# A change to a kernel

A Trainium2 kernel in raw Bass. Each change is traced through the code before it is run; then its result is given, and at the end why.

## The inputs

The reference program's inputs, by name, type and shape:

~~~text
L0_attn_x: float32 [8, 512, 128]
L0_attn_qkv_w: float32 [384, 128]
L0_attn_out_w: float32 [128, 128]
L0_attn_hex_w: float32 [6, 128]
L0_attn_hamming_lambda_logit: float32 []
L0_attn_q6_w: float32 [6, 128]
L0_attn_transforms: float32 [7, 6, 6]
L0_attn_transform_weights: float32 [16, 7]
L0_attn_scale_logit: float32 []
L0_attn_sips_alpha: float32 [1]
L0_attn_sips_beta: float32 [1]
L0_ffn_W_r: float32 [128, 128]
L0_ffn_W_k: float32 [128, 128]
L0_ffn_W_v: float32 [128, 128]
L0_ffn_mu_r: float32 [128]
L0_ffn_mu_k: float32 [128]
~~~

## The kernel

This version passes the check below. Parts that the changes do not touch are left out, as marked.

~~~python
from contextlib import ExitStack
import concourse.bass as bass
from concourse import mybir
from concourse.alu_op_type import AluOpType as ALU
ACT = mybir.ActivationFunctionType
AX = mybir.AxisListType
F32 = mybir.dt.float32
BF16 = mybir.dt.bfloat16
DVE0_ONES = 1
DVE0_TWMAX = 7
DVE0_FEATURES = 8
DVE0_QK = 10
# ... lines 13 to 19 left out
P = 128
LEVELS = 3
# ... lines 22 to 25 left out
HALF_PAIRS = 9
PAIRS = 2 * HALF_PAIRS
LAST_OF_GROUP = [1, 1, 3, 3, 5, 5, 7, 7, 8]
PAIR_BUFFERS = 9
SQUARE = 64
PSUM_PAIRS = 3
BIAS_LAG = 1
EXP_LAG = 3
VALUES_STEPS = [6, 8, 9, 9, 9, 10, 10, 14, 14, 17, 17, 17, 19, 19, 19, 21, 22, 22]
SUMS_STEPS = (15, 5)
Q, K, J, G = range(4)
PREP_UNITS = {0: ["xT2"], 2: ["q2"], 4: ["k2"], 5: ["F2"], 9: ["G2"]}
X_LOAD = 10
# ... lines 39 to 46 stand in the diff
        return SECOND_UNITS.get(t, [])
    return (PREP_UNITS.get(t, []) if prep else []) + (VALUES_UNITS.get(t, []) if values else []) \
        + (POST_UNITS.get(t, []) if post else [])
def period_uses(post, prep, values):
    return [use for t in range(PAIRS) for use in units_at(t, post, prep, values)]
def n_is(n, value):
    return isinstance(n, int) and n == value
class Side:
# ... lines 55 to 63 left out
    def of(uses, act):
        return sum((u in ACT_UNITS) == act for u in uses)
    def start(self, b, act):
        if isinstance(b, int) and b < 1:
            return 0 if b < 0 else self.of(self.uses(-1), act)
        if isinstance(b, int) and b >= self.last:
# ... lines 70 to 77 stand in the diff
    def through(self, b, use):
        act = use in ACT_UNITS
        uses = self.uses(b)
        return self.start(b, act) + self.of(uses[:uses.index(use) + 1], act)
    def before(self, b, use):
        n = self.uses(b).index(use)
        if n:
            last = self.uses(b)[n - 1]
            return last in ACT_UNITS, self.through(b, last)
# ... lines 87 to 90 left out
def build(nc, x, qkv_w, out_w, hex_w, lam_logit, q6_w, transforms, transform_weights, scale_logit,
          alpha, beta, w_r, w_k, w_v, mu_r, mu_k, out):
    B, T, D = x.shape
# ... lines 94 to 96 left out
    JB = T // P
# ... lines 98 to 105 left out
    side_units = Side(B)
    with ExitStack() as ctx:
        def sb(name, shape, dt=F32):
            return ctx.enter_context(nc.sbuf_tensor(name, shape, dt))
        def sem(name):
            return ctx.enter_context(nc.semaphore(name))
        raw = ctx.enter_context(nc.psum_tensor("raw", [P, PSUM_PAIRS, 1024], F32))
        side_bank = ctx.enter_context(nc.psum_tensor("side_bank", [P, 512], F32))
        sums = ctx.enter_context(nc.psum_tensor("sums", [P, 512], F32))
# ... lines 115 to 120 left out
        w_k_mix = [sb(f"w_k_mix{n}", [P, P]) for n in range(2)]
# ... lines 122 to 137 left out
        shift_col = sb("shift_col", [P, LEVELS, 1], BF16)
        shift_f = sb("shift_f", [P, 2])
        minus_half = sb("minus_half", [P, JB])
        q_stack = [sb(f"q_stack{n}", [QK_ROWS, H * T], BF16) for n in range(2)]
        k_stack = [sb(f"k_stack{n}", [QK_ROWS, H * T], BF16) for n in range(2)]
        i_stack = [sb(f"i_stack{n}", [BIAS_ROWS, H * T], BF16) for n in range(2)]
# ... lines 144 to 149 stand in the diff
        ones = probs[:, 7, 1, :]
        ones_rows = probs[0:H, 6].rearrange("p u i -> p (u i)").bitcast(BF16)[:, 0:LEVELS * T]
        shift_row = probs[0:1, 5].rearrange("p u i -> p (u i)").bitcast(BF16)[:, 0:LEVELS * T] \
            .rearrange("p (l i) -> p l i", l=LEVELS)
# ... lines 154 to 156 left out
        whole = sb("whole", [P, 4, T])
        parts = sb("parts", [P, 4, LEVELS, T], BF16)
# ... lines 159 to 167 left out
        x1 = sb("x1", [P, JB, D])
        attn = x1
        x1T = sb("x1T", [P, 1 + T])
# ... lines 171 to 173 left out
        final = sb("final", [P, JB, D])
# ... lines 175 to 184 left out
        s_pool0 = sem("pool_setup")
# ... lines 186 to 194 left out
        exp_done = sem("exp_done")
        mask_done, upper_done = sem("mask_done"), sem("upper_squares_masked")
# ... lines 197 to 201 left out
        act_freed = sem("act_freed")
        x_in, x_second_in = sem("x_in"), sem("x_second_in")
        hi_done, mid_done = [sem(f"hi_done{n}") for n in range(4)], [sem(f"mid_done{n}") for n in range(4)]
        rest_done, lo_done = [sem(f"rest_done{n}") for n in range(4)], [sem(f"lo_done{n}") for n in range(4)]
# ... lines 206 to 211 left out
        first_qk, first_g, second_in = sem("first_qk_in"), sem("first_g_in"), sem("second_in")
# ... lines 213 to 218 left out
        norm_done = sem("norm_done")
        kact_done = sem("kact_done")
        gate_done = sem("gate_done")
# ... lines 222 to 228 stand in the diff
            s = {"sums_T": 0, "attn_T": 1, "y": 2, "x1_T": 0, "kk": 1, "rr": 2, "kv": 0}[stage]
            return raw[:, s, 512 * half:512 * (half + 1)]
        passed = sem("passed")
        block = ctx.enter_context(nc.Block())
        def side_place(b, use):
            if use in ("q1", "k0"):
                u = "qk".index(use[0])
                return raw[:, 2, 512 * u:512 * (u + 1)]
            return side_bank[:]
        def pair_units(t):
            k, j = divmod(t, HALF_PAIRS)
            quad, p = 2 * k + j // 4, j % 4
            heads = [4 * quad + 2 * (p % 2) + u for u in range(2)]
# ... lines 242 to 249 left out
        def last_of_group(t):
            k, j = divmod(t, HALF_PAIRS)
            return k * HALF_PAIRS + LAST_OF_GROUP[j]
        def pair_probs(t):
            return probs[:, t % PAIR_BUFFERS]
        def lagged(b, t, lag):
            return (b, t - lag) if t >= lag else (b - 1, t - lag + PAIRS)
        def stand_alone(eng):
            eng.sem_inc(passed, 1)
        def to_dram(eng, kind, par):
            done = scr_in[kind]
            if kind == Q:
                eng.dma_start(q_rows[par].rearrange("l p i -> p l i"), parts[:, Q]).then_inc(done, 16)
            elif kind == K:
                eng.dma_start(k_rows[par][0:LEVELS].rearrange("l p i -> p l i"), parts[:, K]).then_inc(done, 16)
                eng.dma_start(k_rows[par][LEVELS:].rearrange("l p i -> p l i"),
                             parts[:, K, 0:LEVELS - 1]).then_inc(done, 16)
            elif kind == J:
                eng.dma_start(j_rows[par], parts[0:J_ROWS, J]).then_inc(done, 16)
            else:
                eng.dma_start(lattice_i[par].rearrange("l p i -> p l i"), parts[0:NB * H, G]).then_inc(done, 16)
                eng.dma_start(hamming_i[par].rearrange("l p i -> p l i"),
                             parts[HEX_I:HEX_I + NB, G]).then_inc(done, 16)
        def load_stack(eng, kind, par, ready, heads=(0, H)):
            first, n = heads[0] * T, (heads[1] - heads[0]) * T
            if kind in (Q, K) and heads[0] == 8:
                for copy in range(LEVELS):
                    levels = q_rows[par] if kind == Q else k_rows[par][copy:copy + LEVELS]
                    src = levels.rearrange("l (d h) i -> (l d) (h i)", h=H)
                    eng.dma_start((q_stack if kind == Q else k_stack)[par][copy:QK_ROWS:LEVELS, first:first + n],
                                 src[:, first:first + n]).then_inc(ready, 16)
            elif kind in (Q, K):
                rows = q_rows[par] if kind == Q else k_rows[par]
                level = rows[0:LEVELS].rearrange("l (d h) i -> (l d) (h i)", h=H)[:, first:first + n]
                copies = bass.AP(level.tensor, level.offset,
                                 [[H * T, QK_ROWS // LEVELS], [0 if kind == Q else P * T, LEVELS], [1, n]])
                eng.dma_start((q_stack if kind == Q else k_stack)[par][:, first:first + n], copies).then_inc(ready, 16)
            if kind == J:
                for at, row in ((0, 0), (LAT_ROWS, HEX_J)):
                    eng.dma_start(j_stack[par][at:at + LAT_ROWS, :],
                                 j_rows[par][row:row + LEVELS * NB].rearrange("p l i -> (p l) i")
                                 ).then_inc(ready, 16)
            if kind == G:
                load_lattice(eng, par, ready, heads)
                load_hamming(eng, par, ready, heads)
        def load_lattice(eng, par, ready, heads):
            first, n = heads[0] * T, (heads[1] - heads[0]) * T
            level = lattice_i[par].rearrange("l (e h) i -> (l e) (h i)", h=H)[:, first:first + n]
            if heads[0] == 8:
                for copy in range(LEVELS):
                    eng.dma_start(i_stack[par][copy:LAT_ROWS:LEVELS, first:first + n], level).then_inc(ready, 16)
# ... lines 301 to 309 stand in the diff
                              .broadcast_to([LEVELS * NB, n // T, T])).then_inc(ready, 16)
        @block.sync
        def _(sp):
# ... lines 313 to 315 left out
            for at, w in ((0, q6_w), (HEX_J, hex_w)):
                sp.dma_start(w_nat[at:at + LEVELS * NB, 7, :],
                             w.unsqueeze(0).broadcast_to([LEVELS, NB, D])).then_inc(s_wf, 16)
# ... lines 319 to 326 left out
            for n in range(2):
                sp.dma_start(i_stack[n][SHIFT_ROW:BIAS_ROWS, :],
                             ones_dram.rearrange("h (l i) -> l h i", l=LEVELS)).then_inc(s_const_rows, 16)
# ... lines 330 to 334 left out
            def load_stacks(n, par):
                if n == 1:
                    sp.wait_ge(first_qk, 16 * (STACK_DMAS[Q] + STACK_DMAS[K]))
                    sp.wait_ge(first_g, 16 * STACK_DMAS[G])
                    sp.wait_ge(second_in, 16 * (STACK_DMAS[Q] + STACK_DMAS[K] + STACK_DMAS[G]))
                else:
                    sp.wait_ge(raw_ready, PAIRS * (n - 1))
                    stand_alone(sp)
                for heads, kinds in (((0, 4), (Q, K, J, G)), ((4, 8), (Q, K, G)), ((8, H), (Q, K, G))):
                    if n == 1 and heads[0] == 8:
                        write_rows(2, 0, (Q, K))
                    for kind in kinds:
                        if kind == J and not (isinstance(n, int) and n == 1):
                            sp.wait_ge(bias_ready, PAIRS * (n - 1))
# ... lines 349 to 355 left out
                        elif not heads[0] and not (isinstance(n, int) and n == 1):
                            sp.wait_ge(head_in[kind], 16 * STACK_DMAS[kind] * (n - 1))
                            stand_alone(sp)
                        sp.wait_ge(scr_in[kind], 16 * SCR_DMAS[kind] * (n + 1))
                        part_in = stack_in if heads[0] == 8 or kind == J else quarter_in if heads[0] else head_in
                        load_stack(sp, kind, par, part_in[kind], heads)
            def first_stacks():
                for kind in (J, Q, K):
                    sp.wait_ge(lo_done[kind], 1)
                    to_dram(sp, kind, 0)
                for kind in (Q, K):
# ... lines 367 to 373 stand in the diff
                for kind in (Q, K, G):
                    load_stack(sp, kind, 0, stack_in[kind], (8, H))
                write_rows(1, 1, (K, J, G))
            def period(b, par, post, prep, load=True):
                if post:
                    sp.wait_ge(dve_freed, side_units.start(b, False))
                    stand_alone(sp)
# ... lines 381 to 385 left out
                if post and not load:
                    sp.wait_ge(dve_freed, side_units.through(b, "y"))
# ... lines 388 to 390 left out
            def store(n):
                sp.wait_ge(norm_done, 2 * (n + 1))
                stand_alone(sp)
                sp.dma_start(out[n].rearrange("(n p) c -> p n c", p=P), final[:]).then_inc(stored, 16)
# ... lines 395 to 402 left out
            for half, (_, bs, _) in enumerate(HALVES):
                sp.wait_ge(tail["final"], half + 1)
                sp.dma_start(out[B - 1].rearrange("(n p) c -> p n c", p=P)[:, bs], final[:, bs]).then_inc(stored, 16)
            sp.wait_ge(stored, 16 * (B + 1))
        @block.tensor
        def _(pe):
            def mm(o, lhsT, rhs, start=True, stop=True, **kw):
                return nc.tensor.matmul(o, lhsT, rhs, start=start, stop=stop, **kw)
            def scores(b, par, t):
# ... lines 412 to 425 left out
                if first and t < PSUM_PAIRS:
                    pe.wait_ge(s_dve0, DVE0_SHIFT if t else DVE0_VALUES)
                    if t == 2:
                        pe.wait_ge(act_freed, side_units.through(-1, "k0"))
                else:
                    pe.wait_ge(scores_done, PAIRS * b + t - PSUM_PAIRS + 1)
# ... lines 432 to 448 left out
            def biases(b, par, t):
                first = isinstance(b, int) and b == 0
                if t == 0:
                    pe.wait_ge(stack_in[J], 16 * LAST_DMAS[J] * (b + 1))
                if first and t == 0:
                    pe.wait_ge(first_g, 16 * STACK_DMAS[G])
# ... lines 455 to 461 left out
                pe.wait_ge(tanh_done, PAIRS * b + t + 1)
                if is_square(t):
                    for jb in range(JB):
                        for s in range(2):
                            heads = square_heads(t, s)
                            at = 4 * SQUARE * jb
                            queries = i_stack[par][:, heads[0] * T:(heads[3] + 1) * T] \
                                .rearrange("p (r i) -> p r i", r=4)[:, :, jb * P:jb * P + SQUARE]
                            last = mm(raw[SQUARE * s:SQUARE * (s + 1), t % PSUM_PAIRS, at:at + 4 * SQUARE],
                                      j_stack[par][:, jb * P:jb * P + SQUARE], queries)
                else:
                    for u, bank in enumerate(pair_units(t)):
                        for h, jb, at in bank:
                            n = T - jb * P - SQUARE
                            last = mm(raw[:, t % PSUM_PAIRS, 512 * u + at:512 * u + at + n],
                                      j_stack[par][:, jb * P:(jb + 1) * P],
                                      i_stack[par][:, (h + 1) * T - n:(h + 1) * T])
                last.then_inc(bias_ready, 1)
# ... lines 480 to 486 stand in the diff
                        pe.wait_ge(s_dve0, DVE0_END)
                if t == HALF_PAIRS or (t == 0 and not (isinstance(b, int) and b == 0)):
                    pe.wait_ge(sums_read, 2 * b + k)
# ... lines 490 to 495 stand in the diff
                                      square_values[par][:, jb, 4 * k + r, :], squares[:, at:at + SQUARE],
                                      start=False, stop=(jb == JB - 1), skip_group_check=True)
                    last.then_inc(pv_done, 1)
                    return
                first_pair = last_of_group(t) - 1
                blocks = [[(0, SQUARE, SQUARE, 224)], [(0, SQUARE + 224, SQUARE + 224, 224), (3, 3 * P + SQUARE, 0, SQUARE)],
                          [(1, P + SQUARE, P + SQUARE, T - P - SQUARE)], [(2, 2 * P + SQUARE, 0, P + SQUARE)]][p]
                for n, (jb, first, at, size) in enumerate(blocks):
                    for r in range(4):
                        last = mm(sums[32 * r:32 * r + 32, first:first + size], values[par][:, jb, 4 * (2 * k + s) + r, :],
# ... lines 506 to 518 left out
            def side(b, use):
# ... lines 520 to 522 left out
                if before:
                    pe.wait_ge(act_freed if before[0] else dve_freed, before[1])
                done = act_unit if use in ACT_UNITS else dve_unit
                if use in ("xT1", "xT2"):
                    if n_is(b, -1) and use == "xT2":
# ... lines 528 to 532 left out
                elif use in ("q1", "q2", "k0", "k1", "k2"):
                    pe.wait_ge(dve_freed, side_units.made(b + (2 if use[-1] == "2" else 1), "xT"))
                    last = mm(o, wqT[:] if use[0] == "q" else wkT[:], xT_of(b, use)[:])
                elif use in ("F1", "F2"):
# ... lines 537 to 544 stand in the diff
                    pe.wait_ge(sums_read, 2 * pv + 1 + k)
                    last = four_transposes(o, lambda n: sums_sb[:, k, n * P:(n + 1) * P])
                elif use == "aT":
                    pe.wait_ge(dve_freed, side_units.through(b, "oT1"))
                    last = four_transposes(o, lambda n: attn[:, n, :])
                elif use == "y":
                    pe.wait_ge(dve_freed, side_units.through(b, "aT"))
                    last = four(o, attnT, woT[:])
                elif use == "x1T":
                    pe.wait_ge(norm_done, 2 * pv + 1)
                    last = four_transposes(o, lambda n: x1[:, n, :])
                elif use == "kk":
                    pe.wait_ge(dve_freed, side_units.through(b, "x1T"))
                    mm(o, w_k_mix[0][:], x1T[:, 1:1 + T], stop=False)
                    last = mm(o, w_k_mix[1][:], x1T[:, 0:T], start=False)
                elif use == "rr":
                    pe.wait_ge(dve_freed, side_units.through(b, "x1T"))
# ... lines 562 to 602 left out
            def busy(n, bank=sums):
                for _ in range(n):
                    mm(bank[:, 0:P], ident[:], ident[:])
# ... lines 606 to 611 left out
            transposed(raw[:, 0], [w_nat[:, n, :] for n in (0, 1, 7, 2)]).then_inc(s_wT, 1)
            busy(4)
            pe.wait_ge(s_dve0, DVE0_FEATURES)
            side(-1, "F1")
            busy(3)
            pe.wait_ge(s_dve0, DVE0_TW)
            nc.tensor.transpose(raw[0:NT, 1, 0:H], tw[:], ident[0:H, 0:H]).then_inc(s_twT, 1)
            side(-1, "q1")
            pe.wait_ge(s_dve0, DVE0_TWT)
            for e in range(NB):
                last = mm(raw[0:NB, 1, 512 + e * H:512 + (e + 1) * H],
                          tr_sb[:].rearrange("t (d e) -> t d e", e=NB)[:, :, e], twT[:])
            last.then_inc(s_lat, 1)
# ... lines 625 to 631 stand in the diff
            side(-1, "v1")
            busy(12)
            side(-1, "xT2")
# ... lines 635 to 645 stand in the diff
                period(i, 1, True, True)
                period(i + 1, 0, True, True)
            period(B - 3, 1, True, True)
            period(B - 2, 0, True, False)
            period(B - 1, 1, True, False, False)
            for t in range(PAIRS - BIAS_LAG, PAIRS):
                biases(B - 1, 1, t)
            def transposes(o, src, blocks):
                for n in blocks:
                    last = nc.tensor.transpose(o[:, n * P:(n + 1) * P], src(n), ident[:])
                return last
            pe.wait_ge(sums_read, 2 * B - 1)
            pe.wait_ge(dve_freed, side_units.start(B, False))
# ... lines 659 to 662 left out
            pe.wait_ge(scores_done, PAIRS * B)
            for half, (blocks, _, _) in enumerate(HALVES):
                pe.wait_ge(tail["sums"], half + 1)
                transposes(tail_bank("sums_T", half), lambda n: sums_sb[:, 1, n * P:(n + 1) * P],
                           blocks).then_inc(tail["sums_T"], 1)
            for half, (blocks, _, _) in enumerate(HALVES):
                pe.wait_ge(tail["attn_first"], 1)
                pe.wait_ge(tail["attn"], half + 1)
                transposes(tail_bank("attn_T", half), lambda n: attn[:, n, :], blocks).then_inc(tail["attn_T"], 1)
            for half, (blocks, _, _) in enumerate(HALVES):
                pe.wait_ge(tail["attn_T_out"], half + 1)
                for n in blocks:
# ... lines 675 to 700 stand in the diff
                act.wait_ge(raw_ready, PAIRS * b + t + 1)
                if not (isinstance(b, int) and b == 0 and t < PAIR_BUFFERS):
                    act.wait_ge(pv_done, PAIRS * b + last_of_group(t) - PAIR_BUFFERS + 1)
                if n_is(b, 0) and t == 5:
                    act.wait_ge(s_const_rows, 16 * 4)
                    act.wait_ge(s_ones_d, 16)
                if n_is(b, 0) and t == 7:
                    act.wait_ge(s_wT, 2)
                nc.scalar.activation(pair_probs(t), raw[:, t % PSUM_PAIRS, :].rearrange("p (u i) -> p u i", u=2),
                                     ACT.Tanh).then_inc(tanh_done, 1)
            def exp(b, t):
                act.wait_ge(scores_done, PAIRS * b + t + 1)
                nc.scalar.activation(pair_probs(t), pair_probs(t), ACT.Exp).then_inc(exp_done, 1)
# ... lines 714 to 721 stand in the diff
                    ins = nc.scalar.activation(feats[:], o, ACT.Tanh)
                elif use == "kk":
                    ins = nc.scalar.activation(k_act[:], o, ACT.Relu)
                elif use == "rr":
                    ins = nc.scalar.activation(r_tanh[:].rearrange("p n c -> p (n c)"), o, ACT.Tanh, scale=0.5)
                ins.then_inc(act_freed, 1)
                if use == "kk":
                    act.wait_ge(act_freed, side_units.through(b, "kk"))
                    nc.scalar.activation(k_act[:], k_act[:], ACT.Square).then_inc(kact_done, 1)
# ... lines 731 to 734 left out
            def x_load(n, b, use):
                act.wait_ge(dve_unit, side_units.through(b, use))
# ... lines 737 to 757 left out
                                 accum_out=tw_sum[:]).then_inc(s_twexp, 1)
            x_load(2, -1, "xT1")
            side(-1, "F1")
# ... lines 761 to 768 stand in the diff
            to_dram(act, G, 0)
            act.wait_ge(s_dve0, DVE0_SHIFT)
            nc.scalar.activation(shift_row, shift_col[0:1].broadcast_to([1, LEVELS, T]),
                                 ACT.Copy).then_inc(s_consts, 1)
            act.wait_ge(s_consts, 1)
            for n in range(2):
# ... lines 775 to 780 stand in the diff
                period(i + 1, 0, True, True)
            period(B - 3, 1, True, True)
            period(B - 2, 0, True, False)
            period(B - 1, 1, True, False)
            for t in range(PAIRS - EXP_LAG, PAIRS):
                exp(B - 1, t)
            for half, (_, _, cs) in enumerate(HALVES):
                act.wait_ge(tail["attn_T"], half + 1)
                nc.scalar.activation(attnT[:, cs], tail_bank("attn_T", half)[:, cs], ACT.Copy).then_inc(tail["attn_T_out"], 1)
            for half, (_, _, cs) in enumerate(HALVES):
                act.wait_ge(tail["x1_T"], half + 1)
                nc.scalar.activation(x1T[:, cs.start + 1:cs.stop + 1], tail_bank("x1_T", half)[:, cs],
                                     ACT.Copy).then_inc(tail["x1_T_out"], 1)
            for half, (_, bs, cs) in enumerate(HALVES):
                act.wait_ge(tail["kk"], half + 1)
# ... lines 796 to 798 left out
                nc.scalar.activation(k_act[:, cs], k_act[:, cs], ACT.Square).then_inc(tail["kact"], 1)
                act.wait_ge(tail["rr"], half + 1)
# ... lines 801 to 803 left out
        def _(pool):
            nc.gpsimd.memset(ident[:], 0.0).then_inc(s_pool0, 1)
            pool.wait_ge(s_pool0, 1)
            nc.gpsimd.affine_select(out=ident[:], in_=ident[:], compare_op=ALU.not_equal, fill=1.0, base=0,
                                    pattern=[[-1, P]], channel_multiplier=1).then_inc(s_ident, 1)
            for n in range(2):
                nc.gpsimd.memset(values[n][:], 0.0).then_inc(s_pool0, 1)
            pool.wait_ge(s_pool0, 3)
            for n in range(2):
                for s in range(2):
                    v = values[n][:].rearrange("p j (k s r) m -> p (j k) s r m", k=2, s=2)
                    nc.gpsimd.memset(v[:, :, s, :, NP * s + HD], 1.0).then_inc(s_pool0, 1)
            def square_constants():
                for n in range(2):
                    nc.gpsimd.memset(square_values[n][:], 0.0).then_inc(s_pool0, 1)
                pool.wait_ge(s_pool0, 9)
                for n in range(2):
# ... lines 821 to 826 stand in the diff
                stand_alone(pool)
                if is_square(t):
                    v = v.rearrange("p u (n i) -> p (u n) i", i=SQUARE)
                    nc.gpsimd.affine_select(out=v, in_=v, compare_op=ALU.is_ge, fill=0.0, base=SQUARE,
                                            pattern=[[0, 2 * T // SQUARE], [1, SQUARE]],
                                            channel_multiplier=-1).then_inc(upper_done, 1)
                    pool.wait_ge(upper_done, 2 * b + t // HALF_PAIRS + 1)
                    stand_alone(pool)
                    low = v[0:SQUARE]
                    nc.gpsimd.affine_select(out=low, in_=low, compare_op=ALU.is_ge, fill=0.0, base=0,
                                            pattern=[[0, 2 * T // SQUARE], [1, SQUARE]],
                                            channel_multiplier=-1).then_inc(mask_done, 1)
                    return
                for at in (0, SQUARE if p < 2 else P + SQUARE):
                    block = v[:, :, at:at + SQUARE]
                    last = nc.gpsimd.affine_select(out=block, in_=block, compare_op=ALU.is_ge, fill=0.0, base=SQUARE,
                                                   pattern=[[0, 2], [1, SQUARE]], channel_multiplier=-1)
                last.then_inc(mask_done, 1)
            def rest(n, kind):
                pool.wait_ge(hi_done[kind], n + 1)
                nc.gpsimd.tensor_tensor(whole[:, kind, :], feats[:] if kind == J else whole[:, kind, :],
                                        parts[:, kind, 0, :], ALU.subtract).then_inc(rest_done[kind], 1)
            def mid(n, kind):
                pool.wait_ge(hi_done[kind], n + 1)
                nc.gpsimd.tensor_tensor(parts[:, kind, 1, :], feats[:] if kind == J else whole[:, kind, :],
                                        parts[:, kind, 0, :], ALU.subtract).then_inc(mid_done[kind], 1)
            def lo(n, kind):
                pool.wait_ge(mid_done[kind], n + 1)
                pool.wait_ge(rest_done[kind], n + 1)
# ... lines 856 to 864 left out
            def norm(n, which):
# ... lines 866 to 873 left out
                nc.gpsimd.tensor_tensor(dst[:], dst[:], rstd[:].unsqueeze(2).broadcast_to([P, JB, D]),
                                        ALU.mult).then_inc(norm_done, 1)
            def gated_residual(n):
                pool.wait_ge(dve_freed, side_units.through(n + 1, "kv"))
                nc.gpsimd.tensor_tensor(res[:], gated[:], x1[:], ALU.add).then_inc(gate_done, 1)
            FIRST = {1: [(lo, 1, Q)], 2: [(rest, 1, J), (rest, 1, G)], 3: [(lo, 1, K)], 4: [(lo, 1, J)], 6: [(lo, 1, G)], 8: [(rest, 2, Q)],
# ... lines 880 to 884 left out
            def period(b, par, post, prep, last=False):
                for t in range(PAIRS):
                    if t >= EXP_LAG or post:
                        mask(*lagged(b, t, EXP_LAG))
                    for stage, *a in FIRST.get(t, []) if not post else []:
                        stage(*a)
                    for stage, *a in PREP.get(t, []) if post and prep else []:
                        stage(b + 2, *a)
                    for stage, *a in POST.get(t, []) if post and not (last and t == PAIRS - 1) else []:
                        stage(b - 1, *a)
# ... lines 895 to 901 stand in the diff
            for i in range(1, B - 4, 2):
                period(i, 1, True, True)
                period(i + 1, 0, True, True)
# ... lines 905 to 912 stand in the diff
                for half, (_, bs, _) in enumerate(HALVES):
                    pool.wait_ge(tail[after], 2 * (half + 1))
                    nc.gpsimd.tensor_scalar(var_eps[:, bs], mean_var[:, bs, 1], LN_EPS, None,
# ... lines 916 to 920 left out
        def _(dve):
            made = [0]
            def link(ins):
                made[0] += 1
                ins.then_inc(s_dve0, 1)
                dve.wait_ge(s_dve0, made[0])
# ... lines 927 to 929 left out
            def main(b, t):
                dve.wait_ge(bias_ready, PAIRS * b + t + 1)
                dve.wait_ge(tanh_done, PAIRS * b + t + 1)
                o = pair_probs(t)
                v.scalar_tensor_tensor(out=o, in0=o, scalar=scal[:, 2:3],
                                       in1=raw[:, t % PSUM_PAIRS, :].rearrange("p (u i) -> p u i", u=2),
                                       op0=ALU.mult, op1=ALU.add).then_inc(scores_done, 1)
            def unit(n, use):
                dve.wait_ge(dve_unit, side_units.made(n, use))
                return side_place(n, use + "1" if n_is(n, 0) else use)
            def unit_of(b, use):
                dve.wait_ge(dve_unit, side_units.through(b, use))
                return side_bank[:]
            def x_out(n):
                v.tensor_copy(xT[parity[0]][:], unit(n, "xT")).then_inc(dve_freed, 1)
            def projected(n, kind):
# ... lines 946 to 948 left out
                if kind == Q:
                    v.tensor_scalar(whole[:, Q, :], o, cols[:, 2:3], None, ALU.mult).then_inc(dve_freed, 1)
                else:
                    v.tensor_copy(whole[:, K, :], o).then_inc(dve_freed, 1)
            def hi(n, kind):
                if kind == J:
                    dve.wait_ge(act_freed, side_units.made(n, "F"))
                else:
                    dve.wait_ge(dve_freed, side_units.made(n, {Q: "q", K: "k", G: "G"}[kind]))
                if not (isinstance(n, int) and n == 0):
                    dve.wait_ge(scr_in[kind], 16 * SCR_DMAS[kind] * n)
                v.tensor_copy(parts[:, kind, 0, :],
                              feats[:] if kind == J else whole[:, kind, :]).then_inc(hi_done[kind], 1)
            def mid(n, kind):
                dve.wait_ge(rest_done[kind], n + 1)
                v.tensor_copy(parts[:, kind, 1, :], whole[:, kind, :]).then_inc(mid_done[kind], 1)
            def values_in(n):
                o = unit(n, "v")
                if isinstance(n, int) and n < 2:
                    dve.wait_ge(s_pool0, 13)
                else:
                    dve.wait_ge(pv_done, PAIRS * (n - 1))
# ... lines 971 to 978 left out
            def features_i(n):
                if not (isinstance(n, int) and n == 0):
                    dve.wait_ge(lo_done[G], n)
                v.tensor_copy(whole[:, G, :], unit(n, "G")).then_inc(dve_freed, 1)
            def sums_out(n, k):
                dve.wait_ge(pv_done, PAIRS * n + (k + 1) * PAIRS // 2)
                v.tensor_copy(sums_sb[:, k, :], sums[:]).then_inc(sums_read, 1)
            def normalise(n, k):
# ... lines 987 to 990 left out
                v.tensor_tensor(dst, o[:, :, :, 0:HD],
                                den_inv[:, k].unsqueeze(3).broadcast_to([P, JB, H // 2, HD]),
                                ALU.mult).then_inc(dve_freed, 1)
            def attn_out(n):
                v.tensor_copy(attnT[:], unit_of(n + 1, "aT")).then_inc(dve_freed, 1)
            def stats(n, which, half):
                if which == 0:
                    dve.wait_ge(dve_freed, side_units.through(n + 1, "y"))
# ... lines 999 to 1011 left out
            def x1_out(n):
                v.tensor_copy(x1T[:, 1:1 + T], unit_of(n + 1, "x1T")).then_inc(dve_freed, 1)
            def gate(n):
                o = unit_of(n + 1, "kv").rearrange("p (n c) -> p n c", n=JB)
                dve.wait_ge(act_freed, side_units.through(n + 1, "rr"))
                v.scalar_tensor_tensor(out=gated[:], in0=r_tanh[:], scalar=1.0, in1=o, op0=ALU.add,
                                       op1=ALU.mult).then_inc(dve_freed, 1)
# ... lines 1019 to 1043 left out
            def rest_here(kind):
                dve.wait_ge(hi_done[kind], 1)
                w = whole[:, kind, :]
                v.tensor_tensor(w, w, parts[:, kind, 0, :], ALU.subtract).then_inc(rest_done[kind], 1)
            def lo_here(kind):
                dve.wait_ge(mid_done[kind], 1)
                v.tensor_tensor(parts[:, kind, 2, :], whole[:, kind, :], parts[:, kind, 1, :],
                                ALU.subtract).then_inc(lo_done[kind], 1)
            def wo_heads():
# ... lines 1053 to 1059 left out
                link(v.tensor_scalar(mu_prev[:], mu[:], -1.0, 1.0, ALU.mult, ALU.add))
            def late_weights():
                dve.wait_ge(s_wT, 2)
                link(v.tensor_copy(woT[:], sums[:, 0:P]))
                for n, w in enumerate((w_r_mix, w_k_mix)):
                    src = sums[:, (n + 1) * P:(n + 2) * P]
                    link(v.tensor_scalar(w[0][:], src, mu[:, n:n + 1], None, ALU.mult))
# ... lines 1067 to 1073 stand in the diff
            v.memset(w_nat[:, 7, :], 0.0).then_inc(s_zero, 1)
            link(v.memset(ones_rows, 1.0))
            mark(DVE0_ONES)
            link(v.memset(minus_half[:], -0.5))
            link(v.memset(x1T[:, 0:1], 0.0))
            link(v.memset(lat_map[:], 0.0))
            link(v.memset(ones, 1.0))
            x_out(0)
# ... lines 1082 to 1113 left out
            link(v.tensor_scalar(lat_map[0:NB, 0:NB * H], raw[0:NB, 1, 512:512 + NB * H], cols[0:NB, 1:2], None,
                                 ALU.mult))
            mark(DVE0_LATTICE)
            rest_here(Q)
            mid(0, J)
            mid(0, Q)
            lo_here(Q)
            link(v.tensor_reduce(lat_abs[:], lat_map[0:NB, 0:NB * H].rearrange("d (e h) -> d h e", h=H), AX.X,
                                 ALU.add, apply_absolute_value=True))
            mark(DVE0_ABS)
            link(v.scalar_tensor_tensor(out=cols[:, 3:4], in0=scal[:, 2:3], scalar=-1.0, in1=scal[:, 2:3],
# ... lines 1125 to 1134 stand in the diff
            link(v.scalar_tensor_tensor(out=cols[:, 6:7], in0=cols[:, 4:5], scalar=-1.0, in1=cols[:, 5:6],
                                        op0=ALU.mult, op1=ALU.subtract))
            link(v.tensor_scalar(cols[:, 6:7], cols[:, 6:7], SAFE_SCORE, 0.0, ALU.add, ALU.min))
# ... lines 1138 to 1163 left out
            def divide(k, bs, o, made, done):
                v.reciprocal(den_inv[:, k, bs], o[:, bs, :, HD]).then_inc(tail["den"], 1)
                dve.wait_ge(tail["den"], made)
                dst = attn[:].rearrange("p n (k q d) -> p n k q d", k=2, d=HD)[:, bs, k]
                v.tensor_tensor(dst, o[:, bs, :, 0:HD],
                                den_inv[:, k, bs].unsqueeze(3).broadcast_to([P, bs.stop - bs.start, H // 2, HD]),
                                ALU.mult).then_inc(tail[done], 1)
            def tail_stats(half, blocks, res_name, bn_name, aggr_name):
                dve.wait_ge(tail[res_name], half + 1)
                for n in blocks:
                    v.bn_stats(bn[:, n, :], res[:, n, :]).then_inc(tail[bn_name], 1)
                dve.wait_ge(tail[bn_name], 2 * (half + 1))
                for n in blocks:
                    v.bn_aggr(mean_var[:, n, :], bn[:, n, :]).then_inc(tail[aggr_name], 1)
            def tail_norm(half, blocks, rstd_name, dst, done):
                dve.wait_ge(tail[rstd_name], half + 1)
                for n in blocks:
                    last = v.tensor_scalar(dst[:, n, :], res[:, n, :], mean_var[:, n, 0:1], rstd[:, n:n + 1],
                                           ALU.subtract, ALU.mult)
# ... lines 1183 to 1188 stand in the diff
            for half, (_, bs, _) in enumerate(HALVES):
                dve.wait_ge(tail["sums_T"], half + 1)
                divide(1, bs, split_heads(tail_bank("sums_T", half)), half + 2, "attn")
            dve.wait_ge(xres_in, 16 * B)
            dve.wait_ge(norm_done, 2 * (B - 1))
            for half, (blocks, bs, cs) in enumerate(HALVES):
                dve.wait_ge(tail["y"], half + 1)
                y = tail_bank("y", half).rearrange("p (n c) -> p n c", c=D)
                v.tensor_tensor(res[:, bs], y[:, bs], x_res[:, bs], ALU.add).then_inc(tail["res"], 1)
                tail_stats(half, blocks, "res", "bn", "aggr")
            for half, (blocks, _, _) in enumerate(HALVES):
                tail_norm(half, blocks, "rstd", x1, "x1")
            for half, (blocks, bs, cs) in enumerate(HALVES):
# ... lines 1202 to 1204 left out
                v.scalar_tensor_tensor(out=gated[:, bs], in0=r_tanh[:, bs], scalar=1.0, in1=kv[:, bs], op0=ALU.add,
                                       op1=ALU.mult).then_inc(tail["gated"], 1)
                dve.wait_ge(tail["gated"], half + 1)
                v.tensor_tensor(res[:, bs], gated[:, bs], x1[:, bs], ALU.add).then_inc(tail["res2"], 1)
# ... lines 1209 to 1233 left out
~~~

## The check

Each version is built for the chip and then run in the instruction-level simulator with its race detector on. The run must end, and the outputs must be finite and agree with the reference within bounds. A version can fail by a data race, a semaphore race, a deadlock, NaN or inf, wrong values, a read of memory that it has not written, or a refusal by the build. The simulator fills memory that was never written with NaN and refuses most reads of bytes that still belong to an earlier tile.

## Change 1, to the kernel above

~~~diff
--- before.py
+++ after.py
@@ -39,8 +39,8 @@
 VALUES_UNITS = {10: ["v1"]}
 POST_UNITS = {3: ["oT0"], 6: ["oT1"], 7: ["aT"], 8: ["y"], 11: ["x1T"], 13: ["kk"], 14: ["rr"], 15: ["kv"]}
 AHEAD_FIRST = [3, 4, 7, 8, 9, 10, 11, 14]
-ACT_UNITS = {"k0", "F1", "F2", "kk", "rr"}
-FIRST_UNITS = ["xT1", "F1", "q1", "k0", "G1", "v1", "xT2", "q2", "k2", "F2"]
+ACT_UNITS = {"k0", "G0", "F1", "F2", "kk", "rr"}
+FIRST_UNITS = ["xT1", "F1", "q1", "k0", "G0", "v1", "xT2", "q2", "k2", "F2"]
 SECOND_UNITS = {1: ["G1"], 2: ["xT2"], 3: ["q2"], 4: ["k2"], 6: ["F2"], 7: ["v1"], 13: ["G2"]}
 def units_at(t, post, prep, values):
     if not post:
@@ -70,8 +70,8 @@
             return self.start(b - 1, act) + self.of(self.uses(b - 1), act)
         return (b - 1) * self.of(self.steady, act) + self.of(self.uses(-1) + self.uses(0), act)
     def made(self, n, use):
-        if n_is(n, 0) and use == "k":
-            return self.through(-1, "k0")
+        if n_is(n, 0) and use in ("k", "G"):
+            return self.through(-1, use + "0")
         if use == "v" or n_is(n, 0) or n_is(n, 1) and use == "G":
             return self.through(n - 1, use + "1")
         return self.through(n - 2, use + "2")
@@ -144,6 +144,7 @@
         j_stack = [sb(f"j_stack{n}", [BIAS_ROWS, T], BF16) for n in range(2)]
         values = [sb(f"values{n}", [P, JB, H, 32]) for n in range(2)]
         square_values = [sb(f"square_values{n}", [P, JB, H // 2, 32]) for n in range(2)]
+        square_mask = sb("square_mask", [P, SQUARE])
         probs = sb("probs", [P, PAIR_BUFFERS, 2, T])
         w_nat = probs[:, 8].rearrange("p u (n c) -> p (u n) c", c=P)
         wo_perm = probs[:, 7, 0, 0:P]
@@ -222,7 +223,7 @@
         stored = sem("stored")
         TAIL = ("first_sums_T", "den", "attn_first", "sums", "sums_T", "attn", "attn_T", "attn_T_out", "y", "res",
                 "bn", "aggr", "rstd", "x1", "x1_T", "x1_T_out", "kk", "rr", "relu", "kact", "sig", "kv", "gated",
-                "res2", "bn2", "aggr2", "rstd2", "final")
+                "res2", "bn2", "aggr2", "rstd2", "final", "square")
         tail = {name: sem(f"tail_{name}") for name in TAIL}
         HALVES = [(range(2 * n, 2 * n + 2), slice(2 * n, 2 * n + 2), slice(2 * n * P, (2 * n + 2) * P)) for n in range(2)]
         def tail_bank(stage, half):
@@ -301,9 +302,9 @@
                 return
             eng.dma_start(i_stack[par][0:LAT_ROWS, first:first + n],
                           level.unsqueeze(1).broadcast_to([LEVELS * NB, LEVELS, n])).then_inc(ready, 16)
-        def load_hamming(eng, par, ready, heads):
+        def load_hamming(eng, par, ready, heads, copies=range(LEVELS)):
             first, n = heads[0] * T, (heads[1] - heads[0]) * T
-            for copy in range(LEVELS):
+            for copy in copies:
                 eng.dma_start(i_stack[par][LAT_ROWS + copy:SHIFT_ROW:LEVELS, first:first + n]
                               .rearrange("e (h i) -> e h i", i=T),
                               hamming_i[par].rearrange("l e i -> (l e) i").unsqueeze(1)
@@ -367,7 +368,7 @@
                     sp.wait_ge(scr_in[kind], 16 * SCR_DMAS[kind])
                     load_stack(sp, kind, 0, first_qk, (0, 4))
                 sp.wait_ge(scr_in[G], 16 * SCR_DMAS[G])
-                load_hamming(sp, 0, first_g, (0, 4))
+                load_hamming(sp, 0, first_g, (0, 4), range(LEVELS - 1))
                 for kind in (Q, K, G):
                     load_stack(sp, kind, 0, second_in, (4, 8))
                 write_rows(1, 1, (Q,))
@@ -480,7 +481,8 @@
             def weighted(b, par, t):
                 k, j = divmod(t, HALF_PAIRS)
                 s, p = divmod(j, 4)
-                pe.wait_ge(mask_done, PAIRS * b + last_of_group(t) + 1)
+                if not (n_is(b, B - 1) and t == PAIRS - 1):
+                    pe.wait_ge(mask_done, PAIRS * b + last_of_group(t) + 1)
                 if t == 0:
                     pe.wait_ge(dve_freed, side_units.made(b, "v"))
                     if n_is(b, 0):
@@ -490,6 +492,8 @@
                 if is_square(t):
                     squares = pair_probs(t).rearrange("p u i -> p (u i)")
                     for jb in range(JB):
+                        if n_is(b, B - 1) and t == PAIRS - 1 and jb % 2 == 0:
+                            pe.wait_ge(tail["square"], jb // 2 + 1)
                         for r in range(4):
                             at = 4 * SQUARE * jb + SQUARE * r
                             last = mm(sums[32 * r:32 * r + 32, jb * P:jb * P + SQUARE],
@@ -537,8 +541,8 @@
                     last = mm(o, w_fT[:], xT_of(b, use)[:])
                 elif use == "v1":
                     last = four(o, xT_of(b, use), wvT[:])
-                elif use in ("G1", "G2"):
-                    pe.wait_ge(act_freed, side_units.made(b + int(use[-1]), "F"))
+                elif use in ("G0", "G1", "G2"):
+                    pe.wait_ge(act_freed, side_units.made(0 if use == "G0" else b + int(use[-1]), "F"))
                     last = mm(o, lat_map[:], feats[:])
                 elif use in ("oT0", "oT1"):
                     k = int(use[-1])
@@ -625,7 +629,7 @@
             side(-1, "k0")
             busy(2)
             pe.wait_ge(s_dve0, DVE0_LATTICE)
-            side(-1, "G1")
+            side(-1, "G0")
             busy(4)
             pe.wait_ge(s_dve0, DVE0_ABS)
             mm(raw[:, 1, 0:H], ones[0:NB, 0:P], lat_abs[:]).then_inc(s_bound, 1)
@@ -635,11 +639,10 @@
             busy(4)
             side(-1, "q2")
             late_weights()
-            busy(8, raw[:, 2])
+            side(-1, "k2")
+            busy(4, raw[:, 2])
             scores(0, 0, 0)
-            side(-1, "k2")
             scores(0, 0, 1)
-            busy(2, raw[:, 2])
             side(-1, "F2")
             period(0, 0, False, True)
             for i in range(1, B - 4, 2):
@@ -675,26 +678,35 @@
                     last = mm(tail_bank("y", half)[:, n * P:(n + 1) * P], attnT[:, n * P:(n + 1) * P], woT[:])
                 last.then_inc(tail["y"], 1)
             busy(12)
-            for half, (blocks, _, _) in enumerate(HALVES):
+            def x1_transposes(half):
                 pe.wait_ge(tail["x1"], half + 1)
-                transposes(tail_bank("x1_T", half), lambda n: x1[:, n, :], blocks).then_inc(tail["x1_T"], 1)
-                busy(2)
-            for half, (blocks, _, cs) in enumerate(HALVES):
+                transposes(tail_bank("x1_T", half), lambda n: x1[:, n, :], HALVES[half][0]).then_inc(tail["x1_T"], 1)
+            def k_product(half):
+                cs = HALVES[half][2]
                 pe.wait_ge(tail["x1_T_out"], half + 1)
-                now, prev = slice(cs.start + 1, cs.stop + 1), cs
                 o = tail_bank("kk", half)[:, cs]
-                mm(o, w_k_mix[0][:], x1T[:, now], stop=False)
-                mm(o, w_k_mix[1][:], x1T[:, prev], start=False).then_inc(tail["kk"], 1)
-                for n in blocks:
+                mm(o, w_k_mix[0][:], x1T[:, cs.start + 1:cs.stop + 1], stop=False)
+                mm(o, w_k_mix[1][:], x1T[:, cs], start=False).then_inc(tail["kk"], 1)
+            def r_products(half):
+                for n in HALVES[half][0]:
                     o = tail_bank("rr", half)[:, n * P:(n + 1) * P]
                     mm(o, x1T[:, 1 + n * P:1 + (n + 1) * P], w_r_mix[0][:], stop=False)
                     last = mm(o, x1T[:, n * P:(n + 1) * P], w_r_mix[1][:], start=False)
                 last.then_inc(tail["rr"], 1)
-            for half, (blocks, _, _) in enumerate(HALVES):
+            def v_products(half):
                 pe.wait_ge(tail["kact"], half + 1)
-                for n in blocks:
+                for n in HALVES[half][0]:
                     last = mm(tail_bank("kv", half)[:, n * P:(n + 1) * P], k_act[:, n * P:(n + 1) * P], w_vT[:])
                 last.then_inc(tail["kv"], 1)
+            x1_transposes(0)
+            busy(2)
+            k_product(0)
+            x1_transposes(1)
+            r_products(0)
+            k_product(1)
+            v_products(0)
+            r_products(1)
+            v_products(1)
         @block.scalar
         def _(act):
             def tanh(b, t):
@@ -714,8 +726,8 @@
             def side(b, use):
                 o = side_place(b, use)
                 act.wait_ge(act_unit, side_units.through(b, use))
-                if use == "k0":
-                    ins = nc.scalar.activation(whole[:, K, :], o, ACT.Copy)
+                if use in ("k0", "G0"):
+                    ins = nc.scalar.activation(whole[:, K if use == "k0" else G, :], o, ACT.Copy)
                 elif use in ("F1", "F2"):
                     if use == "F2":
                         act.wait_ge(lo_done[J], b + 2)
@@ -761,8 +773,12 @@
             side(-1, "k0")
             act.wait_ge(act_freed, side_units.through(-1, "k0"))
             nc.scalar.activation(parts[:, K, 0, :], whole[:, K, :], ACT.Copy).then_inc(hi_done[K], 1)
-            act.wait_ge(rest_done[K], 1)
-            nc.scalar.activation(parts[:, K, 1, :], whole[:, K, :], ACT.Copy).then_inc(mid_done[K], 1)
+            side(-1, "G0")
+            act.wait_ge(act_freed, side_units.through(-1, "G0"))
+            nc.scalar.activation(parts[:, G, 0, :], whole[:, G, :], ACT.Copy).then_inc(hi_done[G], 1)
+            for kind in (K, G):
+                act.wait_ge(rest_done[kind], 1)
+                nc.scalar.activation(parts[:, kind, 1, :], whole[:, kind, :], ACT.Copy).then_inc(mid_done[kind], 1)
             act.wait_ge(scr_in[J], 16 * SCR_DMAS[J])
             load_stack(act, J, 0, stack_in[J])
             act.wait_ge(lo_done[G], 1)
@@ -775,6 +791,7 @@
                 act.dma_start(j_stack[n][SHIFT_ROW:BIAS_ROWS, :], shift_row).then_inc(s_const_rows, 16)
             act.wait_ge(scr_in[G], 16 * SCR_DMAS[G])
             load_lattice(act, 0, first_g, (0, 4))
+            load_hamming(act, 0, first_g, (0, 4), (LEVELS - 1,))
             period(0, 0, False, True)
             for i in range(1, B - 4, 2):
                 period(i, 1, True, True)
@@ -821,6 +838,17 @@
                     for s in range(2):
                         half = square_values[n][SQUARE * s:SQUARE * (s + 1)]
                         nc.gpsimd.memset(half[:, :, :, NP * s + HD], 1.0).then_inc(s_pool0, 1)
+            square_constants()
+            def square_mask_constant():
+                nc.gpsimd.memset(square_mask[:], 1.0).then_inc(s_pool0, 1)
+                pool.wait_ge(s_pool0, 14)
+                nc.gpsimd.affine_select(out=square_mask[:], in_=square_mask[:], compare_op=ALU.is_ge, fill=0.0, base=SQUARE,
+                                        pattern=[[1, SQUARE]], channel_multiplier=-1).then_inc(s_pool0, 1)
+                pool.wait_ge(s_pool0, 15)
+                low = square_mask[0:SQUARE]
+                nc.gpsimd.affine_select(out=low, in_=low, compare_op=ALU.is_ge, fill=0.0, base=0,
+                                        pattern=[[1, SQUARE]], channel_multiplier=-1).then_inc(s_pool0, 1)
+            square_mask_constant()
             def mask(b, t):
                 v, p = pair_probs(t), t % HALF_PAIRS % 4
                 pool.wait_ge(exp_done, PAIRS * b + t + 1)
@@ -895,7 +923,6 @@
             for kind in (J, K):
                 rest(0, kind)
                 lo(0, kind)
-            square_constants()
             rest(1, Q)
             rest(1, K)
             period(0, 0, False, True)
@@ -905,8 +932,10 @@
             period(B - 3, 1, True, True)
             period(B - 2, 0, True, False)
             period(B - 1, 1, True, False, True)
-            for t in range(PAIRS - EXP_LAG, PAIRS):
+            for t in range(PAIRS - EXP_LAG, PAIRS - 1):
                 mask(B - 1, t)
+            pool.wait_ge(tail["square"], 2)
+            stand_alone(pool)
             inv_std(B - 2, 1)
             norm(B - 2, 1)
             for after, done, m in (("aggr", "rstd", 2 * B - 2), ("aggr2", "rstd2", 2 * B)):
@@ -1067,7 +1096,7 @@
                     link(v.tensor_scalar(w[1][:], src, mu_prev[:, n:n + 1], None, ALU.mult))
                 link(v.tensor_scalar(w_vT[:], sums[:, 3 * P:4 * P], 0.5, None, ALU.mult))
                 mark(DVE0_END)
-            FIRST = {0: [(hi, 1, J), (mid, 1, Q)], 1: [(features_i, 1), (hi, 1, G)], 2: [(mid, 1, K), (x_out, 2)],
+            FIRST = {1: [(hi, 1, J), (mid, 1, Q), (features_i, 1), (hi, 1, G)], 2: [(mid, 1, K), (x_out, 2)],
                      3: [(projected, 2, Q), (mid, 1, J)], 4: [(projected, 2, K)], 5: [(mid, 1, G)], 7: [(values_in, 1)], 8: [(hi, 2, Q)], 10: [(hi, 2, K)], 11: [(mid, 2, Q)], 12: [(mid, 2, K), (hi, 2, J)],
                      13: [(features_i, 2), (hi, 2, G)], 15: [(mid, 2, J)], 16: [(mid, 2, G)]}
             parity = [0]
@@ -1125,10 +1154,7 @@
                                         op0=ALU.mult, op1=ALU.max))
             link(v.scalar_tensor_tensor(out=cols[:, 4:5], in0=cols[:, 0:1], scalar=float(NB), in1=cols[:, 3:4],
                                         op0=ALU.mult, op1=ALU.add))
-            features_i(0)
-            hi(0, G)
             rest_here(G)
-            mid(0, G)
             lo_here(G)
             dve.wait_ge(s_bound, 1)
             link(v.tensor_reduce(cols[:, 5:6], raw[:, 1, 0:H], AX.X, ALU.max))
@@ -1183,6 +1209,12 @@
                 last.then_inc(tail[done], 1)
             dve.wait_ge(tail["first_sums_T"], 1)
             divide(0, slice(0, JB), split_heads(side_bank[:]), 1, "attn_first")
+            dve.wait_ge(exp_done, PAIRS * B)
+            dve.wait_ge(s_pool0, 16)
+            for u in range(2):
+                squares = pair_probs(PAIRS - 1)[:, u].rearrange("p (n i) -> p n i", i=SQUARE)
+                v.tensor_tensor(squares, squares, square_mask[:].unsqueeze(1).broadcast_to([P, 512 // SQUARE, SQUARE]),
+                                ALU.mult).then_inc(tail["square"], 1)
             dve.wait_ge(pv_done, PAIRS * B)
             for half, (_, _, cs) in enumerate(HALVES):
                 v.tensor_copy(sums_sb[:, 1, cs], sums[:, cs]).then_inc(tail["sums"], 1)
~~~

### Trace

1. Hunks in order.
- `ACT_UNITS`, `FIRST_UNITS`, `made`: the first `G1` becomes the ScalarE unit `G0`, which shifts the `act_*` and `dve_*` counts.
- New SBUF tensor `square_mask` [128, 64] and new semaphore `tail["square"]`.
- `load_hamming` takes `copies`; SP loads copies 0 and 1 on `first_g`.
- `weighted`: the last pair waits on `tail["square"]` instead of `mask_done`.
- PE: `G0` product, `k2` moved ahead of the scores, tail reordered over the `raw` banks.
- ScalarE: evacuates `G0`, makes hi and mid of G, loads hamming copy 2.
- Pool: `square_constants()` moved early, mask constant built on `s_pool0`, last `mask` dropped, wait on `tail["square"]`.
- DVE: `FIRST` step 0 folded into step 1, three G stages removed, mask multiply added.

2. Unit counts in period -1. ScalarE: F1=1, k0=2, G0=3, F2=4. DVE: xT1=1, q1=2, v1=3, xT2=4, q2=5, k2=6. `side_place(-1, "G0")` is `side_bank`. PE waits through `before` on `act_freed` 2, which covers F1's read of that bank. It also waits on `made(0, "F")` = 1 for `feats`. ScalarE waits `act_unit` 3, copies, and raises `act_freed` to 3. Can `v1` overwrite the bank early? Its `before` is G0, so it waits `act_freed` 3. Later periods take their counts from `start`, which follows `ACT_UNITS`.

3. The G chain. ScalarE waits `act_freed` 3 before reading its own write of `whole[:, G]`, then raises `hi_done[G]` to 1. DVE `rest_here(G)` waits for that and raises `rest_done[G]`. ScalarE waits for it and raises `mid_done[G]`, on which `lo_here(G)` waits. Each read follows its writer's completion. The removed `features_i(0)`, `hi(0, G)` and `mid(0, G)` took with them the waits on `dve_unit`, `dve_freed` and `rest_done[G]`; each has the counterpart just listed. None used `link`, so the `DVE0_*` marks keep their values. The second increments of `hi_done[G]` and `rest_done[G]` hang on `features_i(1)`, which waits `lo_done[G]` 1 and so comes after every first-round wait. The copies read PSUM or SBUF and write SBUF, all legal on ScalarE.

4. A cycle in that chain? The mid of G sits behind `rest_done[K]` 1. Pool reaches `rest(0, K)` after `lo(0, J)`, which needs DVE's `mid(0, J)`, and that precedes `rest_here(G)`. `G0` on PE needs `DVE0_LATTICE`, also earlier on DVE. `DVE0_SHIFT` is awaited by ScalarE only after both mids. Lines 1082 to 1113 are left out; the printed waits all point backwards.

5. `s_pool0` by hand: `ident` 1, `values` 2 and 3, four ones columns 4 to 7, `square_values` 8 and 9 (matching the wait on 9), four more 10 to 13 (matching `values_in`). The mask memset is 14, the selects are 15 and 16. The waits on 14, 15 and 16 agree. Can increment 14 stand in for one of 10 to 13 at DVE's wait on 13? The Trainium skill, GPSIMD Engine Reference, says an instruction completes only when all eight cores are done and each core takes its share of one instruction before the next. No core finishes the mask memset before its share of the earlier memsets, so 13 still means those four.

6. Mask values and shapes. `raw` holds 1024 columns for two units, so T = 512 and JB = 4. The first select keeps 64 + i − p ≥ 0 on all partitions, the second i − p ≥ 0 on partitions 0 to 63. These are the two conditions of the square branch of `mask`, whose other pattern entry has step 0. `squares` is [128, 8, 64], as is the broadcast. Both SBUF inputs start at partition 0, and a step-0 broadcast input already appears with `den_inv`. Every byte of `square_mask` is written by the memset before DVE's wait on 16.

7. The last pair, t = 17, slot 17 % 9 = 8. The definition of `is_square` is left out; `LAST_OF_GROUP[8]` = 8 makes it a group of its own. DVE waits `exp_done` 18B, the last exp, then multiplies u=0 (columns 0 to 511) and u=1 (512 to 1023). PE reads `at` = 256·jb + 64·r: jb 0 and 1 end at 511 behind `square` 1, jb 2 and 3 end at 1023 behind `square` 2. PE reading u=0 while DVE writes u=1 touches disjoint bytes. For t = 15 and 16, `last_of_group` is 16, so PE needs `mask_done` 18(B−1)+17. Pool masks through t = 14 in the period, then 15 and 16, reaching exactly that.

8. Tail cycle? DVE waits `first_sums_T` before the multiply, so PE must raise it before `weighted(B-1, 1, 17)`. Lines 659 to 662, where that order is decided, are left out. Pool's `norm(B - 2, 1)` now follows `square` 2, while DVE's `norm_done` wait comes after the multiply, so that pair is acyclic.

9. PE tail, with banks: `x1_T` and `kv` in slot 0, `kk` slot 1, `rr` slot 2, one bank per half. `k_product(0)` waits `x1_T_out` 1 and reads `x1T` 0:257; ScalarE's second copy writes 257:513. `r_products(0)` also ends at 257. `k_product(1)` waits `x1_T_out` 2, which covers `r_products(1)` behind it. `v_products(0)` overwrites slot 0 bank 0 after that copy was awaited, and needs `kact` 1. ScalarE gives it after both copies and `kk` 1, all issued earlier by PE. `kact` 2 needs `rr` 1 and `kk` 2, both earlier. The `rr` banks held `y`, whose read lies upstream of `tail["x1"]` 1 and 2. No bank has two users at once.

10. `first_g`: two SP DMAs plus two ScalarE DMAs give 64, the same four transfers as before, and both printed waiters ask for the full `16 * STACK_DMAS[G]`. ScalarE's copy follows its wait on `scr_in[G]` 32. Rows `LAT_ROWS + 2` with step 3 are disjoint from SP's copies.

11. `k2` earlier: it waits `dve_freed` 5 (q2 evacuated from `side_bank`) and 4 for `xT`, neither printed as depending on a score. `busy(4, raw[:, 2])` writes q1's bank, freed at `dve_freed` 2. The removed `busy` calls carried no waits.

12. `FIRST` step 1: at worst `mid(1, Q)` now follows `main(0, 0)`. SP's `write_rows(1, 1, (Q,))` then comes later, but it stands after the `first_qk`, `first_g` and `second_in` loads, and `stack_in[J]` comes from ScalarE. The printed inputs of pair 0 do not depend on it. `hi(1, J)` still precedes the next F2 through `lo_done[J]` 2. The DVE period body is left out.

13. Space grows by 256 bytes per partition and one semaphore; the total cannot be formed.

14. Weighing: no printed line yields a fault. The riskiest new access is PE's read of slot 8 without `mask_done`, closed by `pe.wait_ge(tail["square"], jb // 2 + 1)` together with `dve.wait_ge(exp_done, PAIRS * B)`. The remaining doubt is a deadlock through the unseen order of step 8 or step 12. The version is expected to pass.

Verdict before the run: it passes the check (chance of passing: 82 in 100).

### Result

The version failed with a data race.

~~~text
RaceCondition: Serialization hazard (Pool instruction with Q7 core 0 writing SBUF partitions 64-79 then Pool instruction with Q7 core 4 writing SBUF partitions 64-79): the earlier instruction is Pool instruction #19 and engine Pool is only synchronized with Pool instructions through #15 when the current instruction issues; two Q7 cores both reading, or both writing, the same 16 SBUF partitions at the same time can corrupt data and hang the Pool engine (seen on trn2 hardware). Make the Pool engine wait for the earlier instruction's completion before it issues the current one.
Earlier instruction:
I-5288 :  PL Memset out=[dt.float32@square_values1_set+65560:[[1024, 64], [32, 32]]] mode=Const constant=1065353216  update:S[pool_setup]++1
Current instruction:
I-5289 :  PL Memset out=[dt.float32@square_mask_set:[[64, 128], [1, 64]]] mode=Const constant=1065353216  update:S[pool_setup]++1
~~~

## Trying a fix

The message names two Pool memsets with no wait between them. I-5288 is the last ones column of `square_constants()`, on `square_values[1][64:128]`; I-5289 is the memset of `square_mask` on all 128 partitions. Pool counts its cores from the operand's start partition, so core 0 writes partitions 64-79 in the first and core 4 in the second. The `s_pool0` wait on 9 orders Pool through #15; the four ones memsets are #16 to #19, raising the count to 13. The added mask memset follows #19 directly. Step 5 of the trace assumed one fixed core per partition. The repair must wait for all four, hence for 13, before the mask memset. That also orders increment 14 after those counted by `values_in`. The later mask instructions already wait on 14 and 15.

~~~diff
--- before.py
+++ after.py
@@ -841,4 +841,5 @@
             square_constants()
             def square_mask_constant():
+                pool.wait_ge(s_pool0, 13)
                 nc.gpsimd.memset(square_mask[:], 1.0).then_inc(s_pool0, 1)
                 pool.wait_ge(s_pool0, 14)
~~~

The wait on 13 completes #16 to #19 before any core starts the mask memset, so cores 0 and 4 cannot both be writing partitions 64-79. All 13 increments come from earlier Pool instructions, so the wait cannot deadlock, and it changes no count. The last select starts at partition 0 and keeps the core mapping of the 128-partition work after it. The failure came early in the run, so a fault in the left-out tail or first period could still show. Chance of passing: 80 in 100.

The patched version passed the check.

The run confirms that a Pool wait on 13 clears the reported race without a deadlock and that the rest of the change passes; the patched version was not run on a chip. The patch cures the fault, since the mask memset is issued only after the four ones memsets complete. It gives up only their overlap with that memset, and every hunk of the change stays. The printed lines show no second place to mend.

## Why change 1 failed

The deciding rule comes from the message: two Q7 cores must not write the same 16 partitions at once, even in different tensors. The Trainium skill, GPSIMD Engine Reference, agrees that consecutive Pool instructions are no barrier.

In the original kernel `rest(1, Q)` came next, behind `hi_done[Q]` 2, which DVE likely raises only after `dve.wait_ge(s_pool0, 13)` in `values_in`. Whether the two cores meet on a chip depends on timing.

The trace in hindsight. Step 5 stood on this very pair and counted `s_pool0` correctly, but it asked only whether increment 14 could satisfy DVE's wait on 13. Its "No core finishes the mask memset before its share of the earlier memsets" holds, since each core takes its instructions in order, but it says nothing of two different cores. The section on the fix says that step 5 assumed one fixed core per partition; its argument needs no such assumption and only leaves the mapping unexamined. The step never compared the partition ranges of the two neighbours.

The printed `half = square_values[n][SQUARE * s:SQUARE * (s + 1)]` starts at partition 64 for s = 1, while `square_mask[:]` starts at 0. The move of `square_constants()` also took away the `hi_done[Q]` wait that used to follow. Step 14's "no printed line yields a fault" was therefore false. The deadlock doubts of steps 8 and 12 did not come true in the simulator, since the patched version keeps those lines.

To carry over. When a change adds or moves Pool instructions, compare the start partition of each with those of the Pool instructions still in flight before it. The cores are counted from each operand's start partition. Where two Pool instructions both write, or both read, the same 16 partitions through different cores, as a write starting at partition 64 and a 128-partition write do here, look for a wait that makes Pool issue the later one only after the earlier one's completion, even if the tensors differ.
